# A change to a kernel

A Trainium2 kernel in raw Bass. Each change is traced through the code before it is run; then its result is given, and at the end why.

## The inputs

From the reference program:

~~~python
kernel_name = 'mk_seq_preln_d4_jaxref_r8_07a5ff'
~~~

The reference program's inputs, by name, type and shape:

~~~text
L0_attn_x: float32 [16, 256, 128]
L0_attn_Wqkv: float32 [384, 128]
L0_attn_Wproj: float32 [128, 128]
L0_attn_bproj: float32 [128]
L0_ffn_w_gate: int32 [384, 128]
L0_ffn_w_up: int32 [384, 128]
L0_ffn_w_down: int32 [128, 384]
L1_attn_Wqkv: float32 [128, 384]
L1_attn_bqkv: float32 [384]
L1_attn_Wout: float32 [128, 128]
L1_attn_bout: float32 [128]
L1_ffn_router_w: float32 [16, 128]
L1_ffn_correction_bias: float32 [16]
L1_ffn_gate_w: float32 [16, 128, 32]
L1_ffn_up_w: float32 [16, 128, 32]
L1_ffn_down_w: float32 [16, 32, 128]
L1_ffn_shared_gate_w: float32 [256, 128]
L1_ffn_shared_up_w: float32 [256, 128]
L1_ffn_shared_down_w: float32 [128, 256]
L2_attn_in_proj_w: float32 [128, 128]
L2_attn_conv_w: float32 [128, 1, 4]
L2_attn_conv_b: float32 [128]
L2_attn_W_q: float32 [128, 128]
L2_attn_W_k: float32 [128, 128]
L2_attn_W_v: float32 [128, 128]
L2_attn_W_alpha: float32 [128, 128]
L2_attn_b_alpha: float32 [128]
L2_attn_W_beta: float32 [128, 128]
L2_attn_b_beta: float32 [128]
L2_attn_out_proj_w: float32 [128, 128]
L2_ffn_W1: float32 [512, 128]
L2_ffn_b1: float32 [512]
L2_ffn_W2: float32 [128, 512]
L2_ffn_b2: float32 [128]
L3_attn_Wr: float32 [128, 2]
L3_attn_br: float32 [2]
L3_attn_step_bias: float32 [3]
L3_attn_ln1_g: float32 [128]
L3_attn_ln1_b: float32 [128]
L3_attn_ln2_g: float32 [128]
L3_attn_ln2_b: float32 [128]
L3_attn_ls1: float32 [128]
L3_attn_ls2: float32 [128]
L3_attn_Wqkv: float32 [128, 384]
L3_attn_Wout: float32 [128, 128]
L3_attn_Wgate: float32 [128, 128]
L3_attn_Win_ssm: float32 [128, 256]
L3_attn_conv_w: float32 [128, 1, 4]
L3_attn_conv_b: float32 [128]
L3_attn_Wout_ssm: float32 [128, 128]
L3_attn_Wg: float32 [128, 8]
L3_attn_W1: float32 [8, 128, 256]
L3_attn_W2: float32 [8, 256, 128]
L3_attn_W3: float32 [8, 128, 256]
L3_ffn_router_kernel_DE: float32 [128, 8]
L3_ffn_kernel_gating_EDF: float32 [8, 128, 256]
L3_ffn_kernel_up_EDF: float32 [8, 128, 256]
L3_ffn_kernel_down_EFD: float32 [8, 256, 128]
~~~

## The kernel

This version passes the check below. Parts that the changes do not touch are left out, as marked.

~~~python
from contextlib import ExitStack
import numpy as np
import concourse.bass as bass
from concourse import mybir
F32 = mybir.dt.float32
F32R = mybir.dt.float32r
BF16 = mybir.dt.bfloat16
I32 = mybir.dt.int32
ALU = mybir.AluOpType
ACT = mybir.ActivationFunctionType
AX = mybir.AxisListType
P = 128
BATCH, T, C = 16, 256, 128
TILES = BATCH * T // P
BLK = 512
NBLK = BATCH * T // BLK
H, HD = 16, 8
# ... lines 18 to 39 left out
        self.sem, self.per, self.base = sem, per, base
    def at(self, it, k=None):
# ... lines 42 to 53 left out
class Kernel:
# ... lines 55 to 59 left out
        self.ps = ctx.enter_context(nc.psum_tensor("ps", [P, 8, 512], F32))
# ... lines 61 to 65 left out
        self.scr2 = self.sb("scr2", [P, 9728])
# ... lines 67 to 80 left out
        self.neghalf = self.sb("neghalf", [P, 64])
# ... lines 82 to 87 left out
        self.combine = self.sb("combine", [P, TILES, 16])
        self.small = self.sb("small", [P, 512])
# ... lines 90 to 93 left out
    def sb(self, name, shape, dt=F32):
        return self.ctx.enter_context(self.nc.sbuf_tensor(name, shape, dt))
    def sem(self, name):
        self.nsem += 1
        return self.ctx.enter_context(self.nc.semaphore(name))
    def signals(self, blocks, **per):
        found = {}
        for name, n in per.items():
            if name not in self.events:
                self.events[name] = [self.sem(name), 1 if name in PRIMED else 0]
            sem, base = self.events[name]
            found[name] = Signal(sem, n, base)
            self.events[name][1] = base + n * blocks
        return found
# ... lines 108 to 114 left out
    def carve(self, *shapes, base=None):
        out, at = [], 0
        base = self.scr if base is None else base
        for s in shapes:
            n = int(np.prod(s))
            v = base[:, at:at + n]
            if len(s) == 2:
                v = v.rearrange("p (a b) -> p a b", b=s[1])
            elif len(s) == 3:
                v = v.rearrange("p (a b c) -> p a b c", b=s[1], c=s[2])
            elif len(s) == 4:
                v = v.rearrange("p (a b c d) -> p a b c d", b=s[1], c=s[2], d=s[3])
            out.append(v)
            at += n
        assert at <= base.shape[1], (at, base.shape)
        return out
# ... lines 131 to 144 left out
class Norm:
    def __init__(self, k, tiles, bank, router=None, tail_t=None, scale=None, shift=None, src=None):
        self.k, self.J, self.bank, self.router, self.tail_t = k, tiles, bank, router, tail_t
        self.scale, self.shift, self.src = scale, shift, src
# ... lines 149 to 167 left out
            dve.wait_ge(self.e["turned"].sem, self.e["turned"].at(it - 1))
# ... lines 169 to 198 left out
        ins.then_inc(self.e["turned"].sem, 1)
# ... lines 200 to 209 left out
    def act(self, act, it):
        k = self.k
        act.wait_ge(self.e["turned"].sem, self.e["turned"].at(it))
        src = k.ps[:, self.bank, 0:self.J * P]
# ... lines 214 to 221 left out
        if self.scale is None:
            act.activation(dst, src, ACT.Copy).then_inc(self.e["xt_ready"].sem, 1)
        else:
            act.activation(dst, src, ACT.Identity, bias=self.shift, scale=self.scale).then_inc(self.e["xt_ready"].sem, 1)
# ... lines 226 to 264 left out
def phase_linear_attention(k):
    nc, ps, w, cst = k.nc, k.ps, k.w["l0"], k.w["const"]
# ... lines 267 to 269 left out
    xs, qneg, kneg, phq, phk, vb, bd, ksb, rden, oT, tmp = k.carve(
        (512,), (512,), (4, 128), (512,), (4, 128), (4, 129), (2, 128), (2, 128), (512,), (512,), (4, 128),
        base=k.scr2)
# ... lines 273 to 285 left out
    def pe(pe):
# ... lines 287 to 306 left out
        def late(it, stage):
            if stage == 0:
# ... lines 309 to 314 left out
                ins.then_inc(e["out_ready"].sem, 1)
# ... lines 316 to 325 left out
    def act(act):
        def body(it, late):
            for n, t in enumerate((qneg, kneg)):
                act.wait_ge(e["neg_ready"].sem, e["neg_ready"].at(it, n + 1))
                act.activation(t, t, ACT.Exp).then_inc(e["exp_ready"].sem, 1)
# ... lines 331 to 334 left out
            act.activation(vb[:, :, 0:128].rearrange("p (b t) c -> p b t c", b=2), kpart(128),
                           ACT.Copy).then_inc(e["v_ready"].sem, 1)
            late()
        over_late(act, NBLK, body, lambda it: ln.act(act, it))
    def dve(dve):
        dve.wait_ge(k.arrive["l0"], 16)
        def body(it, late):
# ... lines 342 to 347 left out
            if begun(it):
                dve.wait_ge(e["out_ready"].sem, e["out_ready"].at(it - 1))
# ... lines 350 to 362 left out
        def late(it, stage):
            if stage == 0:
                dve.wait_ge(e["out_ready"].sem, e["out_ready"].at(it))
# ... lines 366 to 371 left out
                dve.tensor_tensor(oT, ps[:, 4, :], rden, ALU.mult).then_inc(e["norm_ready"].sem, 1)
            if stage == 1:
# ... lines 374 to 378 left out
                xb = k.X[:, bass.ts(it, 4), :]
# ... lines 380 to 386 left out
def phase_ffn(k, w, chunks, per_y, func=ACT.Silu, b1=None, comb_t=None, routed=0, comb=None, finish=None, ln=None,
              pre=None, store=None, consts=None):
    nc, ps = k.nc, k.ps
# ... lines 390 to 396 left out
    read, normed, turned, routes = (1, 4, 6, 8) if outs > 1 else (-1, 1, 2, 4)
# ... lines 398 to 548 left out
def tiles4(ap):
    return ap.rearrange("p (j c) -> p j c", c=P)
def row4(ap, n=4):
    return ap.rearrange("p (a c) -> p a c", a=1).broadcast_to([P, n, ap.shape[1]])
# ... lines 553 to 569 left out
def spread_last(ap, m):
    return ap.rearrange("p (n a) -> p n a", a=1).broadcast_to([P, ap.shape[1], m])
def phase_route_groups(k, comb_t):
    nc, ps, cst, w = k.nc, k.ps, k.w["const"], k.w["l1f"]
# ... lines 574 to 577 left out
    def act(act):
        act.wait_ge(e["bounded"].sem, e["bounded"].at(0))
        act.activation(expn, expn, ACT.Exp, scale=-1.0).then_inc(e["score_exp"].sem, 1)
        def body(it):
            act.wait_ge(t["comb_turned"].sem, t["comb_turned"].at(it))
            act.activation(comb_t[0:16, bass.ts(it, BLK)], ps[0:16, 0, :], ACT.Copy).then_inc(t["comb_kept"].sem, 1)
# ... lines 584 to 594 left out
    def pool(pool):
        pool.wait_ge(e["combined"].sem, e["combined"].at(0))
        def body(it):
# ... lines 598 to 600 left out
            pool.tensor_copy(stage, k.combine[:, bass.ts(it, 4), :]).then_inc(t["staged"].sem, 1)
# ... lines 602 to 645 left out
def phase_route_two(k, renormalise):
    cst = k.w["const"]
# ... lines 648 to 652 left out
    def act(act):
        act.wait_ge(e["shifted"].sem, e["shifted"].at(0))
        act.activation(v, v, ACT.Exp).then_inc(e["prob_exp"].sem, 1)
        if soft:
            act.wait_ge(s["gap_ready"].sem, s["gap_ready"].at(0))
            act.activation(pair[:, 0, :], pair[:, 0, :], ACT.Exp).then_inc(s["gap_exp"].sem, 1)
    def dve(dve):
        dve.tensor_reduce(top[:, 0:TILES], k.logits[:, :, 0:8], AX.X, ALU.max)
        dve.drain()
        dve.tensor_tensor(v, k.logits[:, :, 0:8], spread_last(top[:, 0:TILES], 8),
                          ALU.subtract).then_inc(e["shifted"].sem, 1)
# ... lines 664 to 675 left out
        if soft:
            dve.tensor_reduce(pair[:, 1, :], v, AX.X, ALU.max)
            dve.drain()
            dve.tensor_tensor(pair[:, 0, :], pair[:, 1, :], pair[:, 0, :], ALU.subtract).then_inc(s["gap_ready"].sem, 1)
# ... lines 680 to 716 left out
        (2, 4, 256), (2, 4, 256), (2, 4, 256), (2, 256), (2, 2, 4, 32), (2, 2, 128), base=k.scr_r))
class AttentionConstants:
# ... lines 719 to 721 left out
    def sp(self, sp):
# ... lines 723 to 725 left out
        if self.biased:
            for n, src in enumerate(("bq", "bk")):
                for r in range(4):
                    for g in range(4):
                        at = 64 * (g // 2) + 16 * r + g % 2
                        sp.dma_start(bqk[at:at + 15:2, n:n + 1], w[src][32 * g:32 * g + 8, r:r + 1]).then_inc(
# ... lines 732 to 745 left out
        for n, src in enumerate(("wq", "wk")):
# ... lines 747 to 785 left out
    for it in range(n):
# ... lines 787 to 789 left out
def phase_attention(k, name, w, biased, causal, finish, ln):
    nc, ps, cst = k.nc, k.ps, k.w["const"]
# ... lines 792 to 795 left out
    PT, on, oT, tmp = k.carve((2, 4, 512), (2, 128), (256,), (2, 128), base=k.scr)
# ... lines 797 to 808 left out
    def sp(sp):
        for c in range(BATCH):
            for half in range(2):
# ... lines 812 to 816 left out
                for n, dst, parts in ((0, qa, (0, 0, 1, 1)), (1, ka, (2, 3, 2, 3))):
                    for slot in range(4):
                        sp.dma_start(dst[slot:P:4, c % 2, 2 * half:2 * half + 2, :].bitcast(F32),
                                     split[64 * half:64 * half + 64, c % 2, parts[slot], :].bitcast(F32)).then_inc(sig.sem, 16)
    def pool(pool):
        def combined(c, half):
# ... lines 823 to 833 left out
            pool.tensor_tensor(comb[:, half, :, :, 8:16], four, comb[:, half, :, :, 0:8].bitcast(F32),
                               ALU.subtract).then_inc(e["comb_ready"].sem, 1)
# ... lines 836 to 843 left out
    def pe(pe):
# ... lines 845 to 876 left out
        def scores(c, p, turn):
# ... lines 878 to 894 left out
            if turn == 4 and causal:
                for a in range(2):
                    pe.matmul(ps[:, 2 * x + a, 0:P], i100, mnat[:, 0:P], start=False, stop=True, skip_group_check=True)
                    ins = pe.matmul(ps[:, 2 * x + a, 384:512], i100, mnat[:, 384:512], start=False, stop=True,
                                    skip_group_check=True)
                ins.then_inc(e["nat_ready"].sem, 1)
        def values(c, g, kt):
            if kt == 0:
                pe.wait_ge(e["prob_ready"].sem, e["prob_ready"].at(c, 2 * g + 2))
                if g == 0:
                    pe.wait_ge(e["v_kept"].sem, e["v_kept"].at(c))
                    if has(c - 1):
                        pe.wait_ge(e["o_kept"].sem, e["o_kept"].at(c - 1))
# ... lines 908 to 914 left out
        def turn_values(c):
            pe.wait_ge(e["o_kept"].sem, e["o_kept"].at(c))
# ... lines 917 to 922 left out
            ins.then_inc(e["o_turned"].sem, 1)
# ... lines 924 to 1011 left out
    def act(act):
        def exponentials(b, s):
# ... lines 1014 to 1019 left out
            act.activation(PT[:, g % 2, 2 * x:2 * x + 2, :], ps[:, 4:6, :],
                           ACT.Exp).then_inc(e["prob_ready"].sem, 1)
# ... lines 1022 to 1029 left out
        def keep_maxima(c, half):
# ... lines 1031 to 1037 left out
            act.activation(mt[:, half, :], ps[:, 7, 0:256], ACT.Copy).then_inc(e["mt_kept"].sem, 1)
# ... lines 1039 to 1046 left out
        def keep_sums(c):
            act.wait_ge(e["pv_done"].sem, e["pv_done"].at(c))
            if has(c - 1):
                act.wait_ge(e["o_turned"].sem, e["o_turned"].at(c - 1))
            act.activation(ob, ps[:, 6, :], ACT.Copy).then_inc(e["o_kept"].sem, 1)
# ... lines 1052 to 1060 left out
        def keep_logits(c):
            act.wait_ge(ln.e["logits_ready"].sem, ln.e["logits_ready"].at(c))
            n = ln.router.shape[1]
            act.activation(k.logits[:, 2 * c:2 * c + 2, 0:n], ps[:, 7, 256:256 + 2 * n].rearrange("p (j n) -> p j n", n=n),
                           ACT.Copy).then_inc(ln.e["logits_read"].sem, 1)
# ... lines 1066 to 1085 left out
    def dve(dve):
# ... lines 1087 to 1099 left out
        def low(c):
            if has(c - 2):
                dve.wait_ge(here(c, 0).sem, here(c, 0).at(c // 2 - 1))
                dve.wait_ge(here(c, 1).sem, here(c, 1).at(c // 2 - 1))
            dve.wait_ge(e["qk_high"].sem, e["qk_high"].at(c))
            for n in range(2):
                dve.scalar_tensor_tensor(split[:, c % 2, 2 * n + 1, :], ps[:, 7, n * 256:n * 256 + 256], bqk[:, n:n + 1],
                                         split[:, c % 2, 2 * n, :].bitcast(F32), ALU.add,
                                         ALU.subtract).then_inc(e["qk_split"].sem, 1)
        def normalised(c):
            dve.wait_ge(e["o_turned"].sem, e["o_turned"].at(c))
            if has(c - 1):
                dve.wait_ge(e["heads_turned"].sem, e["heads_turned"].at(c - 1))
            turned = ps[:, 7, :].rearrange("p (n a u d) -> p n a u d", a=8, u=2, d=HD)
# ... lines 1114 to 1140 left out
    dve.drain()
def two(ap):
    return ap.rearrange("p (s t) -> p s t", s=2)
def phase_delta_inputs(k, qkv, alpha, beta):
    nc, ps, w = k.nc, k.ps, k.w["l2a"]
# ... lines 1146 to 1152 stand in the diff
            if begun(it):
                pe.wait_ge(e["conv_ready"].sem, e["conv_ready"].at(it - 1))
            pe.matmul(ps[:, 0, :], w["win"], k.XT[:, bass.ts(it, BLK)], start=True,
                      stop=True).then_inc(e["xp_ready"].sem, 1)
            late()
# ... lines 1158 to 1167 left out
    def act(act):
# ... lines 1169 to 1171 left out
            late()
        def late(it):
            act.wait_ge(e["five_ready"].sem, e["five_ready"].at(it))
            act.activation(sq, ps[:, 1:5, 0:256], ACT.Square).then_inc(e["squares"].sem, 1)
            act.wait_ge(e["gates_ready"].sem, e["gates_ready"].at(it))
# ... lines 1177 to 1186 stand in the diff
        def body(it, late):
            dve.wait_ge(e["xp_ready"].sem, e["xp_ready"].at(it))
            conv_taps(dve, two(c), two(ps[:, 0, :]), w["cw"], w["cb"])
            dve.drain().then_inc(e["conv_ready"].sem, 1)
            late()
# ... lines 1192 to 1194 left out
        def late(it):
            dve.wait_ge(e["five_ready"].sem, e["five_ready"].at(it))
            dve.tensor_tensor(gz[:, 1], tiles4(ps[:, 5, :]), row4(w["bb"]), ALU.add)
            dve.wait_ge(e["squares"].sem, e["squares"].at(it))
            dve.tensor_tensor(gz[:, 0], ps[:, 1:5, 384:512], row4(w["ba"]), ALU.add).then_inc(e["gates_ready"].sem, 1)
            dve.tensor_reduce(n2.rearrange("p a b -> p (a b)"), sq.rearrange("p a (b d) -> p (a b) d", d=64), AX.X, ALU.add)
            dve.drain()
            dve.tensor_scalar(n2, n2, 1e-24, None, ALU.max).then_inc(e["norms_ready"].sem, 1)
            dve.wait_ge(e["gates_kept"].sem, e["gates_kept"].at(it))
            dve.tensor_reduce(ab, gz.rearrange("p a j (h d) -> p (a j h) d", d=64), AX.X, ALU.add)
            dve.drain()
            dve.tensor_scalar(alpha[:, bass.ts(it, 4), :], ab[:, 0:8].rearrange("p (j h) -> p j h", h=2), 1.0 / 64, None,
# ... lines 1207 to 1223 stand in the diff
    k.add_phase(pe=pe, act=act, pool=pool, dve=dve)
def phase_decays(k, alpha, la, gam):
    ps, cst = k.ps, k.w["const"]
    e = k.signals(1, clamped=1, logs=1, log_sums=1)
    def dve(dve):
        dve.tensor_scalar(alpha, alpha, 1e-19, None, ALU.max).then_inc(e["clamped"].sem, 1)
    def act(act):
        act.wait_ge(e["clamped"].sem, e["clamped"].at(0))
        act.activation(la, alpha, ACT.Ln).then_inc(e["logs"].sem, 1)
        act.wait_ge(e["log_sums"].sem, e["log_sums"].at(0))
        act.activation(gam, ps[:, 0, 0:128].rearrange("p (a b) -> p a b", a=2), ACT.Exp)
    def pe(pe):
        pe.wait_ge(e["logs"].sem, e["logs"].at(0))
        flat = la.rearrange("p t h -> p (t h)")
        pe.matmul(ps[:, 0, 0:64], cst["upinc"], flat, start=True, stop=True)
        pe.matmul(ps[:, 0, 64:128], cst["gt"], flat, start=True, stop=True).then_inc(e["log_sums"].sem, 1)
    k.add_phase(dve=dve, act=act, pe=pe)
# ... lines 1241 to 1258 stand in the diff
        return 2 * t + h
    def hs(h):
# ... lines 1261 to 1268 stand in the diff
        return slice(4 * it, 4 * it + 4)
    def chunk(ap, c):
# ... lines 1271 to 1347 stand in the diff
            for n in range(4):
                for a in range(2):
                    small(block(2 * hf + 1, n, a), Y0[parts[a], 4 * hf + n, :], eye[parts[a], :], n == 0, (64 * a, 64 * a))
            for n in range(4):
                for a in range(2):
                    ins = small(block(2 * hf + 1, 4 + n, a), eye[parts[a], :], Y0[parts[a], 4 * hf + n, :], False,
                                (64 * a, 64 * a))
            ins.then_inc(e["xy_ready"].sem, 1)
        def apply_low(it, l, hf):
            wait(pe, "xy_kept", it, 2 * (l - 1) + hf + 1)
            if l == 1:
# ... lines 1359 to 1365 stand in the diff
            wait(pe, "lx_masked", it, 2 * (l - 1) + hf + 1)
            for n in range(4):
                for a in range(2 if l < LV - 1 else 1):
                    y = Y0[parts[a], 4 * hf + n, :] if l == 1 else XY[parts[a], hf, 1, n, :]
                    small(block(2 * hf + 1, n, a), y, T1[parts[a], 4 * hf + n, :], False, (64 * a, 64 * a))
            for n in range(4):
                for a in range(2):
                    y = Y0[parts[a], 4 * hf + n, :] if l == 1 else XY[parts[a], hf, 1, n, :]
                    ins = small(block(2 * hf + 1, 4 + n, a), T1[parts[a], 4 * hf + n, :], y, False, (64 * a, 64 * a))
            ins.then_inc(e["xy_ready"].sem, 1)
# ... lines 1376 to 1382 stand in the diff
            wait(pe, "below_kept", it, hf + 1)
            for n in range(4):
                un = 4 * hf + n
                ins = small(block(2 * hf, n, 0), T1[parts[1], un, :], XTm[parts[1], un, 64:128], True, (64, 0), True)
            ins.then_inc(e["corner_ready"].sem, 1)
        def first_values(v):
            wait(pe, "corner_kept", v)
            wait(pe, "out_read", v - 1)
# ... lines 1391 to 1395 left out
        def state(v):
            wait(pe, "u0_kept", v)
            wait(pe, "wkt_ready", v)
            if there(v - 2):
                pe.wait_ge(ln.e["xt_ready"].sem, ln.e["xt_ready"].at(v - 2))
            for b in range(2):
                ins = pe.matmul(ps[:, 7, b * P:(b + 1) * P], wkt[:, b, :], U[:, 2 * b, :], start=True, stop=True)
# ... lines 1403 to 1435 stand in the diff
                ins = pe.matmul(ps[:, 6, t * P:(t + 1) * P], oT[:, t * P:(t + 1) * P], w["wout"], start=True, stop=True)
            ins.then_inc(e["out_ready"].sem, 1)
        def gap(it, n):
            a, v, z = it + 1, it - 1, it - 2
            if there(v):
                if n == 1:
                    first_values(v)
                if n == 2:
                    state(v)
                if n == 3:
# ... lines 1446 to 1466 stand in the diff
            for hf in range(2):
                if there(it - 1):
                    apply_below(it - 1, hf)
                if there(it):
                    deposit(it, hf)
            for hf in range(2):
                if there(it - 1):
# ... lines 1474 to 1482 left out
        for it in range(-1, NBLK + 2):
            window(it)
    def act(act):
        def four(bank, n, rows):
            return ps[rows, bank, 256 * n:256 * n + 256].rearrange("p (n c) -> p n c", c=64)
        def keep_xy(it, l, hf):
            wait(act, "xy_ready", it, 2 * l + hf + 1)
# ... lines 1490 to 1493 left out
            else:
                if hf == 0:
                    wait(act, "u1_ready", it - 1)
                act.activation(XY[parts[0], hf, 0], four(2 * hf + 1, 0, parts[0]), ACT.Copy)
                for a in range(2):
                    ins = act.activation(XTm[parts[a], units(hf), 64 * a:64 * a + 64], four(2 * hf + 1, 1, parts[a]), ACT.Copy)
            ins.then_inc(e["xy_kept"].sem, 1)
        def keep_corner(it, hf):
# ... lines 1502 to 1528 stand in the diff
                ln.act(act, z)
# ... lines 1530 to 1544 stand in the diff
                    keep_xy(it, 0, hf)
            for hf in range(2):
                if there(it - 1):
                    keep_corner(it - 1, hf)
            gap(it, 0)
            for l in range(1, LV):
                for hf in range(2):
                    gap(it, 2 * l - 1 + hf)
                    if there(it):
                        keep_xy(it, l, hf)
        for it in range(-1, NBLK + 3):
            window(it)
    def dve(dve):
# ... lines 1558 to 1561 left out
            dve.tensor_copy(eye[parts[a], :], cst["ident"][parts[a], c])
# ... lines 1563 to 1569 left out
        def mask_level(it, l, hf):
            wait(dve, "lx_ready", it, 2 * (l - 1) + hf + 1)
            if l > 1:
                wait(dve, "xy_ready", it, 2 * (l - 1) + hf + 1)
            else:
                wait(dve, "corner_ready", it - 1, hf + 1)
            dve.tensor_tensor(T1[:, units(hf), :], raw(hf), row4(levels[:, l - 1, :]),
                              ALU.mult).then_inc(e["lx_masked"].sem, 1)
        def keep_below(it, hf):
# ... lines 1579 to 1665 stand in the diff
                        mask_level(it, l, hf)
                    gap(it, 2 * l - 1 + hf)
        for it in range(-1, NBLK + 2):
            window(it)
    k.add_phase(pe=pe, act=act, dve=dve, pool=pool)
def phase_ternary(k, names):
    ps, cst, w = k.ps, k.w["const"], k.w["l2f"]
    e = k.signals(len(names), abs_rows=1, abs_sum=1)
# ... lines 1674 to 1702 left out
def phase_mix_inputs(k, xp, ssm, gate, wsum, rest):
    nc, ps, w, cst = k.nc, k.ps, k.w["l3a"], k.w["const"]
# ... lines 1705 to 1735 left out
    def act(act):
        def body(it):
# ... lines 1738 to 1742 left out
            act.activation(gg, tiles4(ps[:, 2, :]), ACT.Sigmoid).then_inc(e["g_gate"].sem, 1)
# ... lines 1744 to 1792 left out
def eight_layers(nc, dram):
    with ExitStack() as ctx:
        k = Kernel(nc, ctx, dram)
        region = lambda at, n: k.region[:, at:at + n * TILES].rearrange("p (t c) -> p t c", t=TILES)
        X = k.X
        phase_setup(k)
        phase_linear_attention(k)
        def add_y(bias=None):
            def finish(dve, it, acc, tmp, e):
                y = tiles4(k.ps[:, 4, :])
                xb = X[:, bass.ts(it, 4), :]
# ... lines 1804 to 1814 left out
        def add_attention(dve, it, y, tmp, e):
            dve.tensor_tensor(tmp, y, row4(k.w["l1a"]["bout"], 2), ALU.add).then_inc(e["proj_read"].sem, 1)
            dve.drain()
            xb = X[:, bass.ts(it, 2), :]
# ... lines 1819 to 1827 left out
        qkv = region(0, 384)
        heads = lambda at: k.small[:, at:at + 64].rearrange("p (t h) -> p t h", h=2)
        alpha, beta, la = heads(0), heads(64), heads(128)
        gam = k.small[:, 192:320].rearrange("p (a b) -> p a b", a=2)
# ... lines 1832 to 1844 left out
        def blend(dve, it, y, tmp, e):
            tl = bass.ts(it, 2)
            dve.tensor_tensor(tmp, y, gate[:, tl, :], ALU.mult).then_inc(e["proj_read"].sem, 1)
# ... lines 1848 to 1854 left out
        phase_attention(k, "l3a", w, False, False, blend,
                        Norm(k, 2, 7, router=w["wg"], tail_t=tail_t, scale=w["g2"], shift=w["be2"],
                             src=lambda t: xp[:, t, :]))
# ... lines 1858 to 1879 left out
        def last(dve, it, acc, tmp, e):
            xb = X[:, bass.ts(it, 4), :]
# ... lines 1882 to 1892 left out
        block = ctx.enter_context(nc.Block())
# ... lines 1894 to 1908 left out
def phase_twice_normed(k, xp, consts):
    first = k.signals(NBLK, var1_ready=1, rstd1_ready=1)
    w = k.w["l3a"]
    ln = Norm(k, 4, 7, scale=w["g1"], shift=w["be1"], src=lambda t: xp[:, t, :])
    def dve(dve):
        def body(it):
# ... lines 1915 to 1922 left out
            dve.tensor_scalar_add(k.vare[:, :], k.mv[:, :, 1], LN_EPS).then_inc(first["var1_ready"].sem, 1)
            dve.wait_ge(first["rstd1_ready"].sem, first["rstd1_ready"].at(it))
# ... lines 1925 to 1928 left out
            xb = k.X[:, bass.ts(it, 4), :]
# ... lines 1930 to 1933 left out
    def pool(pool):
        def body(it):
            pool.wait_ge(first["var1_ready"].sem, first["var1_ready"].at(it))
            if begun(it):
                pool.wait_ge(ln.e["xn_ready"].sem, ln.e["xn_ready"].at(it - 1))
            pool.tensor_tensor(k.rstd[:, :], k.vare[:, :], k.neghalf[:, 0:4], ALU.pow).then_inc(first["rstd1_ready"].sem, 1)
# ... lines 1940 to 1979 left out
def layout(x):
# ... lines 1981 to 1983 left out
    qkv = g("L0_attn_Wqkv").T
    w["l0"] = dict(wq=qkv[:, 0:128], wkv=qkv[:, 128:384], wproj=g("L0_attn_Wproj").T, bproj=rows(g("L0_attn_bproj")))
    qkv, b = g("L1_attn_Wqkv"), g("L1_attn_bqkv")
# ... lines 1987 to 1989 left out
    flat = lambda m: m.transpose(1, 0, 2).reshape(P, -1)
# ... lines 1991 to 2002 left out
    qkv = g(n + "Wqkv")
# ... lines 2004 to 2034 left out
~~~

## The check

Each version is built for the chip and then run in the instruction-level simulator with its race detector on. The run must end, and the outputs must be finite and agree with the reference within bounds. A version can fail by a data race, a semaphore race, a deadlock, NaN or inf, wrong values, a read of memory that it has not written, or a refusal by the build. The simulator fills memory that was never written with NaN and refuses most reads of bytes that still belong to an earlier tile.

## Change 1, to the kernel above

~~~diff
--- before.py
+++ after.py
@@ -1146,7 +1146,7 @@
     e = k.signals(NBLK, xp_ready=1, conv_ready=1, conv_gate=1, xc_ready=1, five_ready=1, gates_ready=1,
                   gates_kept=1, squares=1, norms_ready=1, inverse_norms=1, five_read=1)
     c, sg, xc, gz, sq, n2, rn, ab = k.carve(
-        (512,), (512,), (512,), (2, 4, 128), (4, 256), (4, 4), (4, 4), (16,))
+        (512,), (512,), (512,), (2, 4, 128), (4, 256), (4, 4), (4, 6), (16,))
     def pe(pe):
         pe.wait_ge(k.arrive["l2a"], 16)
         def body(it, late):
@@ -1177,10 +1177,11 @@
             act.activation(gz, gz, ACT.Sigmoid).then_inc(e["gates_kept"].sem, 1)
         over_late(act, NBLK, body, late)
     def pool(pool):
+        pool.memset(rn[:, :, 4:6], 1.0)
+        pool.drain()
         def body(it):
             pool.wait_ge(e["norms_ready"].sem, e["norms_ready"].at(it))
-            pool.tensor_tensor(rn.rearrange("p a b -> p (a b)"), n2.rearrange("p a b -> p (a b)"), k.neghalf[:, 0:16],
-                               ALU.pow).then_inc(e["inverse_norms"].sem, 1)
+            pool.tensor_tensor(rn[:, :, 0:4], n2, k.neghalf[:, 0:16].rearrange("p (a b) -> p a b", b=4), ALU.pow).then_inc(e["inverse_norms"].sem, 1)
         over(pool, NBLK, body)
     def dve(dve):
         dve.wait_ge(k.arrive["l2a"], 16)
@@ -1207,17 +1208,13 @@
                               ALU.mult)
             dve.tensor_scalar(beta[:, bass.ts(it, 4), :], ab[:, 8:16].rearrange("p (j h) -> p j h", h=2), -1.0 / 64, None,
                               ALU.mult)
-            dve.tensor_scalar(ab[:, 8:16], ab[:, 8:16], 1.0 / 64, None, ALU.mult)
             dve.drain()
             dve.wait_ge(e["inverse_norms"].sem, e["inverse_norms"].at(it))
             for j in range(4):
                 t = it * 4 + j
-                dve.tensor_tensor(qkv[:, t, 0:256].rearrange("p (b d) -> p b d", d=64),
-                                  ps[:, 1 + j, 0:256].rearrange("p (b d) -> p b d", d=64), spread_last(rn[:, j, :], 64),
-                                  ALU.mult)
-                ins = dve.tensor_tensor(qkv[:, t, 256:384].rearrange("p (b d) -> p b d", d=64),
-                                        ps[:, 1 + j, 256:384].rearrange("p (b d) -> p b d", d=64),
-                                        spread_last(ab[:, 8 + 2 * j:10 + 2 * j], 64), ALU.mult)
+                ins = dve.tensor_tensor(qkv[:, t, :].rearrange("p (b d) -> p b d", d=64),
+                                        ps[:, 1 + j, 0:384].rearrange("p (b d) -> p b d", d=64),
+                                        spread_last(rn[:, j, :], 64), ALU.mult)
             ins.then_inc(e["five_read"].sem, 1)
             dve.drain()
         over_late(dve, NBLK, body, late)
@@ -1241,18 +1238,17 @@
 def phase_delta_rule(k, qkv, beta, la, gam):
     nc, ps, cst, w = k.nc, k.ps, k.w["const"], k.w["l2a"]
     LV = 6
-    e = k.signals(NBLK, bk_ready=1, slg_ready=1, ratio_sum=2, ratio_exp=2, ratio_ready=2, qk_turned=4, qk_kept=4,
-                  tri_made=2, low_kept=2, carried_kept=1, qk_made=2, qkt_kept=2, seed_ready=1, xy_ready=2 * LV, xy_kept=2 * LV,
+    e = k.signals(NBLK, sums_ready=1, fade_ready=1, dim_ready=1, ratio_sum=2, ratio_exp=2, ratio_ready=2, qk_turned=4,
+                  qk_kept=4, tri_made=2, tri_kept=4, seed_ready=1, xy_ready=2 * LV, xy_kept=2 * LV,
                   lx_ready=2 * (LV - 1), lx_masked=2 * (LV - 1), below_ready=2, below_kept=2, corner_ready=2,
                   corner_kept=2, wkt_ready=1, u0_ready=1, u0_kept=1, s_ready=1, s_kept=1, carry_ready=1, rhs_ready=1,
-                  qs_kept=1, u1_ready=1, u1_kept=1, o_ready=1, o_kept=1, o_turned=1, oT_kept=1, out_ready=1, out_read=1)
+                  u1_ready=1, u1_kept=1, o_ready=1, oT_kept=1, out_ready=1, out_read=1)
     ln = Norm(k, 4, 7)
-    bk, slg, ratio, low, below = k.carve((4, 128), (8, 128), (8, 128), (2, 8, 64), (2, 8, 64))
-    qkt, Y0, XY, T1, XTm, levels, first, eye, U, S, RQ, O, wkt, kqT, kqc0 = k.carve(
-        (2, 8, 128), (8, 64), (2, 2, 4, 64), (8, 64), (8, 128), (5, 64), (64,), (64,), (4, 128), (2, 128), (2, 2, 128),
-        (4, 128), (2, 128), (4, 3, 128), (2, 2, 128), base=k.scr2)
-    kqc = kqc0, k.combine.rearrange("p t c -> p (t c)").rearrange("p (b n c) -> p b n c", b=2, n=2)
-    oT = O.rearrange("p t c -> p (t c)")
+    slu, ratio, fade, kqo = k.carve((8, 128), (8, 128), (8, 128), (2, 2, 384))
+    tri, Y0, XY, T1, XTm, levels, first, eye, U, S, R, oT, wkt, dim = k.carve(
+        (2, 8, 256), (8, 64), (2, 2, 4, 64), (8, 64), (8, 128), (5, 64), (64,), (64,), (4, 128), (2, 128), (2, 128),
+        (512,), (2, 128), (2, 128), base=k.scr2)
+    kqe = k.combine.rearrange("p t c -> p (t c)").rearrange("p (b c) -> p b c", b=2)
     parts = (slice(0, 64), slice(64, 128))
     masks = k.sem("level_masks"), k.sem("level_turned")
     def unit(t, h):
@@ -1261,8 +1257,6 @@
         return slice(64 * h, 64 * h + 64)
     def units(hf):
         return slice(4 * hf, 4 * hf + 4)
-    def by_head(ap):
-        return ap.rearrange("p (t h) c -> p h t c", h=2)
     def heads(ap):
         return ap.rearrange("p t (h d) -> p t h d", d=64)
     def tl(it):
@@ -1271,77 +1265,82 @@
         return ap.rearrange("p (b c) d -> p c b d", c=2)[:, c]
     def spread_heads(ap, n):
         return ap.rearrange("p t (h a) -> p t h a", a=1).broadcast_to([P, n, 2, 64])
+    def decays(n, v, c):
+        return chunk(gam[:, n, 8 * v:8 * v + 8].rearrange("p (t h) -> p t h", h=2), c)
+    def turned(a, t):
+        return kqe[:, t // 2, :] if t % 2 == 0 else kqo[:, a % 2, t // 2, :]
     def there(it):
         return 0 <= it < NBLK
     def wait(eng, name, it, n=None):
         if there(it):
             eng.wait_ge(e[name].sem, e[name].at(it, n))
     def pool(pool):
+        flat = beta.rearrange("p t h -> p (t h)")
+        pool.tensor_tensor(gam[:, 1], gam[:, 1], flat, ALU.mult)
+        pool.drain()
         def window(it):
             a, p, v, z = it + 2, it + 1, it, it - 2
             if there(z):
                 ln.pool(pool, z)
             if there(a):
                 wait(pool, "qk_turned", a - 1)
-                pool.tensor_tensor(heads(bk), heads(qkv[:, tl(a), 128:256]), spread_heads(beta[:, tl(a), :], 4),
-                                   ALU.mult).then_inc(e["bk_ready"].sem, 1)
+                pool.tensor_tensor(heads(dim), heads(chunk(qkv[:, tl(a), 0:128], 1)), spread_heads(decays(0, a, 1), 2),
+                                   ALU.mult).then_inc(e["dim_ready"].sem, 1)
             if there(v):
                 wait(pool, "s_ready", v - 1)
-                decay = gam[:, 1, 8 * v:8 * v + 8].rearrange("p (t h) -> p t h", h=2)
-                pool.tensor_tensor(heads(wkt), heads(chunk(qkv[:, tl(v), 128:256], 0)),
-                                   spread_heads(decay.rearrange("p (b c) h -> p c b h", c=2)[:, 0], 2),
+                pool.tensor_tensor(heads(wkt), heads(chunk(qkv[:, tl(v), 128:256], 0)), spread_heads(decays(1, v, 0), 2),
                                    ALU.mult).then_inc(e["wkt_ready"].sem, 1)
             if there(p):
-                for h in range(2):
-                    wait(pool, "ratio_exp", p, h + 1)
-                    r = by_head(ratio)[:, h]
-                    pool.tensor_tensor(r, r, row4(cst["upinc"]), ALU.mult).then_inc(e["ratio_ready"].sem, 1)
-                wait(pool, "qk_kept", p)
-                wait(pool, "carry_ready", p - 2)
-                pool.tensor_copy(kqc[p % 2], kqT.rearrange("p (b c) n d -> p c b n d", c=2)[:, 1, :, 1:3, :]).then_inc(
-                    e["carried_kept"].sem, 1)
+                for c in range(2):
+                    wait(pool, "ratio_exp", p, c + 1)
+                    if c == 0:
+                        pool.drain()
+                    pool.tensor_tensor(ratio[:, units(c)], ratio[:, units(c)], fade[:, units(c)],
+                                       ALU.mult).then_inc(e["ratio_ready"].sem, 1)
             if there(a):
                 wait(pool, "ratio_sum", a - 1)
                 logs = la[:, tl(a), :].rearrange("p t h -> p (t h)")
-                pool.tensor_tensor(slg, row4(cst["gt"], 8), spread_last(logs, P), ALU.mult).then_inc(e["slg_ready"].sem, 1)
+                pool.tensor_tensor(slu, row4(cst["upinc"], 8), spread_last(logs, P), ALU.mult).then_inc(e["sums_ready"].sem, 1)
+                pool.drain()
+                rates = beta[:, tl(a), :].rearrange("p t h -> p (t h)")
+                pool.tensor_tensor(fade, row4(cst["upinc"], 8), spread_last(rates, P), ALU.mult)
         for it in range(-2, NBLK + 2):
             window(it)
     def pe(pe):
         pe.transpose(ps[:, 7, 0:P], cst["lvl"][:, 0:P], cst["ident"]).then_inc(masks[1], 1)
         pe.wait_ge(masks[0], 1)
         def ratio_sums(a):
-            wait(pe, "slg_ready", a)
-            for h in range(2):
-                wait(pe, "qkt_kept", a - 1, h + 1)
-                for t in range(4):
-                    ins = pe.matmul(ps[:, 4 + h, t * P:(t + 1) * P], slg[:, unit(t, h), :], cst["upinc"],
-                                    start=True, stop=True)
-                ins.then_inc(e["ratio_sum"].sem, 1)
+            wait(pe, "sums_ready", a)
+            wait(pe, "tri_kept", a - 1)
+            for c in range(2):
+                pe.matmul(ps[:, 4 + c, :], cst["gt"], slu[:, units(c)].rearrange("p u c -> p (u c)"), start=True,
+                          stop=True).then_inc(e["ratio_sum"].sem, 1)
         def turn_qk(a, t):
-            if t == 0:
-                wait(pe, "bk_ready", a)
             if t < 2:
                 wait(pe, "ratio_exp", a, t + 1)
             else:
                 wait(pe, "qk_kept", a, t - 1)
-            for n, src in enumerate((qkv[:, 4 * a + t, 128:256], bk[:, t, :], qkv[:, 4 * a + t, 0:128])):
+            srcs = [qkv[:, 4 * a + t, 128:256], qkv[:, 4 * a + t, 0:128]]
+            if t % 2:
+                wait(pe, "dim_ready", a)
+                srcs.append(dim[:, t // 2, :])
+            for n, src in enumerate(srcs):
                 ins = pe.transpose(ps[:, 4 + t % 2, n * P:(n + 1) * P], src, cst["ident"])
             ins.then_inc(e["qk_turned"].sem, 1)
-        def squares(a, h, n, name):
-            for t in range(4):
-                ins = pe.matmul(ps[:, 4 + h, t * P:(t + 1) * P], kqT[hs(h), t, 0, :], kqT[hs(h), t, 1 + n, :],
-                                start=True, stop=True)
-            ins.then_inc(e[name].sem, 1)
-        def key_square(a, h):
+        def squares(a, c):
             wait(pe, "qk_kept", a)
-            squares(a, h, 0, "tri_made")
-        def query_square(a, h):
-            wait(pe, "low_kept", a, h + 1)
-            squares(a, h, 1, "qk_made")
+            wait(pe, "tri_kept", a, 2 * c)
+            for t in range(2 * c, 2 * c + 2):
+                for h in range(2):
+                    ins = pe.matmul(ps[:, 4 + h, 256 * (t % 2):256 * (t % 2) + 256], turned(a, t)[hs(h), 0:128],
+                                    turned(a, t)[hs(h), 0:256], start=True, stop=True)
+            ins.then_inc(e["tri_made"].sem, 1)
         def block(bank, n, a):
             return ps[parts[a], bank, n * 64:n * 64 + 64]
         def small(out, left, right, start, pos, stop=False):
             return pe.matmul(out, left, right, start=start, stop=stop, tile_position=pos, skip_group_check=True)
+        def low(it, un, a):
+            return tri[parts[a], it % 2, un, 64 * a:64 * a + 64]
         def deposit(it, hf):
             wait(pe, "seed_ready", it)
             wait(pe, "xy_kept", it - 1, 2 * (LV - 1) + hf + 1)
@@ -1359,7 +1358,7 @@
                 wait(pe, "corner_kept", it - 1, hf + 1)
             for n in range(4):
                 for a in range(2):
-                    ins = small(block(2 * hf, n, a), low[parts[a], it % 2, 4 * hf + n, :], XY[parts[a], hf, 0, n, :], True,
+                    ins = small(block(2 * hf, n, a), low(it, 4 * hf + n, a), XY[parts[a], hf, 0, n, :], True,
                                 (64 * a, 64 * a), True)
             ins.then_inc(e["lx_ready"].sem, 1)
         def grow(it, l, hf):
@@ -1376,7 +1375,7 @@
         def apply_below(it, hf):
             wait(pe, "xy_kept", it, 2 * (LV - 1) + hf + 1)
             for n in range(4):
-                ins = small(block(2 * hf, n, 1), below[parts[0], it % 2, 4 * hf + n, :], XY[parts[0], hf, 0, n, :], True,
+                ins = small(block(2 * hf, n, 1), tri[parts[0], it % 2, 4 * hf + n, 64:128], XY[parts[0], hf, 0, n, :], True,
                             (0, 64), True)
             ins.then_inc(e["below_ready"].sem, 1)
         def corner(it, hf):
@@ -1403,33 +1402,27 @@
             ins.then_inc(e["s_ready"].sem, 1)
         def carry(v):
             wait(pe, "s_kept", v)
-            wait(pe, "carried_kept", v)
-            for n in range(2):
-                for b in range(2):
-                    ins = pe.matmul(ps[:, 6, (2 * n + b) * P:(2 * n + b + 1) * P], kqc[v % 2][:, b, n, :],
-                                    S[:, b, :], start=True, stop=True)
+            for b in range(2):
+                ins = pe.matmul(ps[:, 6, b * P:(b + 1) * P], turned(v, 2 * b + 1)[:, 0:128], S[:, b, :], start=True,
+                                stop=True)
             ins.then_inc(e["carry_ready"].sem, 1)
         def second_values(v):
             wait(pe, "rhs_ready", v)
             for b in range(2):
                 for h in range(2):
                     ins = pe.matmul(ps[:, 7, b * P + 64 * h:b * P + 64 * h + 64], XTm[:, unit(2 * b + 1, h), :],
-                                    RQ[:, 0, b, hs(h)], start=True, stop=True)
+                                    R[:, b, hs(h)], start=True, stop=True)
             ins.then_inc(e["u1_ready"].sem, 1)
         def outputs(v):
             wait(pe, "u1_kept", v)
-            wait(pe, "qs_kept", v)
-            wait(pe, "qkt_kept", v)
+            for b in range(2):
+                pe.matmul(ps[:, 6, (2 * b + 1) * P:(2 * b + 2) * P], S[:, b, :], turned(v, 2 * b + 1)[:, 256:384],
+                          start=(b == 0), stop=False, skip_group_check=True)
             for t in range(4):
                 for h in range(2):
-                    ins = pe.matmul(ps[:, 6, t * P + 64 * h:t * P + 64 * h + 64], qkt[:, v % 2, unit(t, h), :],
-                                    U[:, t, hs(h)], start=True, stop=True)
+                    ins = pe.matmul(ps[hs(h), 6, t * P:(t + 1) * P], U[:, t, hs(h)], tri[:, v % 2, unit(t, h), 128:256],
+                                    start=False, stop=False, tile_position=(0, 64 * h), skip_group_check=True)
             ins.then_inc(e["o_ready"].sem, 1)
-        def turn_outputs(v):
-            wait(pe, "o_kept", v)
-            for t in range(4):
-                ins = pe.transpose(ps[:, 7, t * P:(t + 1) * P], O[:, t, :], cst["ident"])
-            ins.then_inc(e["o_turned"].sem, 1)
         def project(v):
             wait(pe, "oT_kept", v)
             for t in range(4):
@@ -1446,21 +1439,20 @@
                     carry(v)
                 if n == 5:
                     second_values(v)
-                if n == 6:
+                if n == 7:
                     outputs(v)
-                if n == 7:
-                    turn_outputs(v)
                 if n == 9:
                     project(v)
             if there(a):
                 if n == 0:
                     ratio_sums(a)
-                if 2 <= n <= 5:
+                if n in (2, 3):
                     turn_qk(a, n - 2)
-                if n in (7, 8):
-                    key_square(a, n - 7)
-                if n in (9, 10):
-                    query_square(a, n - 9)
+                if n == 4:
+                    turn_qk(a, 2)
+                    turn_qk(a, 3)
+                if n in (6, 8):
+                    squares(a, (n - 6) // 2)
             if there(z) and n == 10:
                 ln.pe(pe, z)
         def window(it):
@@ -1502,27 +1494,29 @@
             wait(act, "corner_ready", it, hf + 1)
             act.activation(XTm[parts[0], units(hf), 64:128], four(2 * hf, 0, parts[0]),
                            ACT.Copy).then_inc(e["corner_kept"].sem, 1)
-        def ratios(a, h):
-            wait(act, "ratio_sum", a, h + 1)
-            wait(act, "qkt_kept", a - 1)
-            act.activation(by_head(ratio)[:, h], tiles4(ps[:, 4 + h, :]), ACT.Exp).then_inc(e["ratio_exp"].sem, 1)
+        def ratios(a, c):
+            wait(act, "ratio_sum", a, c + 1)
+            wait(act, "tri_kept", a - 1)
+            act.activation(ratio[:, units(c)].rearrange("p u c -> p (u c)"), ps[:, 4 + c, :],
+                           ACT.Exp).then_inc(e["ratio_exp"].sem, 1)
         def keep_qk(a, t):
             wait(act, "qk_turned", a, t + 1)
             if t == 0:
-                wait(act, "qk_made", a - 1)
-                wait(act, "carried_kept", a - 1)
-            act.activation(kqT[:, t].rearrange("p n c -> p (n c)"), ps[:, 4 + t % 2, 0:384],
-                           ACT.Copy).then_inc(e["qk_kept"].sem, 1)
+                wait(act, "tri_made", a - 1)
+            if t == 1:
+                wait(act, "o_ready", a - 2)
+            n = 384 if t % 2 else 256
+            act.activation(turned(a, t), ps[:, 4 + t % 2, 0:n], ACT.Copy).then_inc(e["qk_kept"].sem, 1)
         def keep_values(v, c):
             name = "u%d_" % c
             wait(act, name + "ready", v)
             if c == 0:
                 wait(act, "o_ready", v - 1)
             act.activation(chunk(U, c), tiles4(ps[:, 6 + c, 0:256]), ACT.Copy).then_inc(e[name + "kept"].sem, 1)
-        def keep_turned(v):
-            wait(act, "o_turned", v)
+        def keep_outputs(v):
+            wait(act, "o_ready", v)
             wait(act, "out_ready", v - 1)
-            act.activation(oT, ps[:, 7, :], ACT.Copy).then_inc(e["oT_kept"].sem, 1)
+            act.activation(oT, ps[:, 6, :], ACT.Copy).then_inc(e["oT_kept"].sem, 1)
         def gap(it, n):
             a, v, z = it + 1, it - 1, it - 3
             if n == 0 and there(z):
@@ -1530,15 +1524,18 @@
             if there(a):
                 if n in (1, 2):
                     ratios(a, n - 1)
-                if 3 <= n <= 6:
-                    keep_qk(a, n - 3)
+                if n == 3:
+                    keep_qk(a, 0)
+                    keep_qk(a, 1)
+                if n in (4, 5):
+                    keep_qk(a, n - 2)
             if there(v):
                 if n == 1:
                     keep_values(v, 0)
                 if n == 6:
                     keep_values(v, 1)
                 if n == 8:
-                    keep_turned(v)
+                    keep_outputs(v)
         def window(it):
             for hf in range(2):
                 if there(it):
@@ -1579,87 +1576,62 @@
             wait(dve, "below_ready", it, hf + 1)
             wait(dve, "xy_ready", it, 2 * (LV - 1) + hf + 1)
             dve.tensor_copy(T1[parts[1], units(hf), :], raw(hf)[parts[1]]).then_inc(e["below_kept"].sem, 1)
-        def triangles(a, h):
-            wait(dve, "tri_made", a, h + 1)
-            wait(dve, "ratio_ready", a, h + 1)
+        def triangles(a, c):
+            wait(dve, "tri_made", a, c + 1)
+            wait(dve, "ratio_ready", a, c + 1)
             wait(dve, "below_ready", a - 2)
-            lt, rt = tiles4(ps[:, 4 + h, :]), by_head(ratio)[:, h]
-            for s in range(2):
-                c = slice(64 * s, 64 * s + 64)
-                dve.tensor_tensor(by_head(low[:, a % 2])[parts[s], h], lt[parts[s], :, c], rt[parts[s], :, c], ALU.mult)
-            dve.tensor_tensor(by_head(below[:, a % 2])[parts[0], h], lt[parts[0], :, 64:128], rt[parts[0], :, 64:128],
-                              ALU.mult).then_inc(e["low_kept"].sem, 1)
+            wait(dve, "o_ready", a - 2)
+            for h in range(2):
+                one_head = lambda ap: ap.rearrange("p (t h) c -> p h t c", h=2)[:, h]
+                out = one_head(tri[:, a % 2, units(c)]).rearrange("p t (n c) -> p t n c", n=2)
+                decay = one_head(ratio[:, units(c)]).rearrange("p t (n c) -> p t n c", n=1).broadcast_to([P, 2, 2, P])
+                dve.tensor_tensor(out, ps[:, 4 + h, :].rearrange("p (t n c) -> p t n c", t=2, n=2), decay,
+                                  ALU.mult).then_inc(e["tri_kept"].sem, 1)
         def seeds(a):
             wait(dve, "xy_ready", a - 1, 4)
             dve.drain()
-            dve.tensor_tensor(Y0, low[:, a % 2], row4(first, 8), ALU.mult)
+            for s in range(2):
+                dve.tensor_tensor(Y0[parts[s]], tri[parts[s], a % 2, :, 64 * s:64 * s + 64],
+                                  row4(first, 8)[parts[s]], ALU.mult)
             dve.drain()
             dve.tensor_tensor(Y0, Y0, row4(eye, 8), ALU.add).then_inc(e["seed_ready"].sem, 1)
-        def query_triangle(a, h):
-            wait(dve, "qk_made", a, h + 1)
-            wait(dve, "o_ready", a - 2)
-            dve.tensor_tensor(by_head(qkt[:, a % 2])[:, h], tiles4(ps[:, 4 + h, :]), by_head(ratio)[:, h],
-                              ALU.mult).then_inc(e["qkt_kept"].sem, 1)
         def keep_state(v):
             wait(dve, "s_ready", v)
-            wait(dve, "carry_ready", v - 1)
+            wait(dve, "o_ready", v - 1)
             dve.tensor_tensor(S, tiles4(ps[:, 7, 0:256]), row4(cst["bd64"], 2), ALU.mult).then_inc(e["s_kept"].sem, 1)
-        def carried(v, n):
-            decay = gam[:, 0, 8 * v:8 * v + 8].rearrange("p (t h) -> p t h", h=2)
-            if n == 0:
-                wait(dve, "carry_ready", v)
-                wait(dve, "u1_ready", v - 1)
-            ins = dve.tensor_tensor(heads(RQ[:, n]), heads(tiles4(ps[:, 6, 256 * n:256 * n + 256])),
-                                    spread_heads(decay.rearrange("p (b c) h -> p c b h", c=2)[:, 1], 2), ALU.mult)
-            if n == 0:
-                dve.drain()
-                dve.tensor_tensor(RQ[:, 0], chunk(qkv[:, tl(v), 256:384], 1), RQ[:, 0],
-                                  ALU.add).then_inc(e["rhs_ready"].sem, 1)
-            else:
-                ins.then_inc(e["qs_kept"].sem, 1)
-        def keep_outputs(v):
-            wait(dve, "o_ready", v)
-            wait(dve, "out_ready", v - 1)
-            o4 = tiles4(ps[:, 6, :])
-            dve.tensor_copy(chunk(O, 0), chunk(o4, 0))
-            dve.tensor_tensor(chunk(O, 1), chunk(o4, 1), RQ[:, 1], ALU.add)
-            dve.drain().then_inc(e["o_kept"].sem, 1)
-        def add_rows(v):
+        def carried(v):
+            wait(dve, "carry_ready", v)
+            wait(dve, "u1_ready", v - 1)
+            dve.tensor_tensor(heads(R), heads(tiles4(ps[:, 6, 0:256])), spread_heads(decays(0, v, 1), 2), ALU.mult)
+            dve.drain()
+            dve.tensor_tensor(R, chunk(qkv[:, tl(v), 256:384], 1), R, ALU.add).then_inc(e["rhs_ready"].sem, 1)
+        def subtract_rows(v):
             wait(dve, "out_ready", v)
             xb = k.X[:, tl(v), :]
-            dve.tensor_tensor(xb, xb, tiles4(ps[:, 6, :]), ALU.add)
+            dve.tensor_tensor(xb, xb, tiles4(ps[:, 6, :]), ALU.subtract)
             dve.drain().then_inc(e["out_read"].sem, 1)
         def gap(it, n):
             a, v, z = it + 1, it - 1, it - 2
-            if n == 0:
-                if there(it):
-                    query_triangle(it, 1)
             if n == 1 and there(z):
                 ln.stats(dve, z)
             if there(v):
                 if n == 2:
                     keep_state(v)
-                if n in (3, 4):
-                    carried(v, n - 3)
+                if n == 3:
+                    carried(v)
             if n == 5 and there(z):
                 ln.normalise(dve, z)
-            if there(v):
-                if n == 6:
-                    keep_outputs(v)
             if there(a):
-                if n in (7, 8):
-                    triangles(a, n - 7)
+                if n in (6, 8):
+                    triangles(a, (n - 6) // 2)
                 if n == 9:
                     seeds(a)
-                if n == 10:
-                    query_triangle(a, 0)
             if there(v) and n == 10:
-                add_rows(v)
+                subtract_rows(v)
         def window(it):
             for hf in range(2):
                 if there(it - 1):
                     keep_below(it - 1, hf)
-            gap(it, 0)
             for l in range(1, LV):
                 for hf in range(2):
                     if there(it):
~~~

### Trace

1. The hunks in order.
 - `carve` in `phase_delta_inputs`: `rn` grows from (4, 4) to (4, 6).
 - Pool: memset of `rn[:, :, 4:6]` to 1.0 and a drain, then the pow into `rn[:, :, 0:4]`.
 - DVE: the scaling of `ab[:, 8:16]` goes, and one 384-column multiply per tile writes q, k and v into `qkv`.
 - `phase_delta_rule`: new signals (`sums_ready`, `dim_ready`, `tri_kept=4`), and new buffers `slu`, `fade`, `kqo`, `tri`, `R`, `dim`, `kqe`.
 - Pool: `gam[:, 1]` times `beta`; then `dim`, `wkt`, `ratio` times `fade`, `slu`.
 - PE: `ratio_sums`, `turn_qk`, `squares` in banks 4 and 5; `carry` and a transposed `outputs` in bank 6; gap numbers move.
 - ACT: `ratios`, `keep_qk`, `keep_outputs` with new waits and gap numbers.
 - DVE: `triangles`, `seeds`, `carried`, `subtract_rows`.

2. Space. `scr2`: 4096+512+1024+512+1024+320+64+64+512+256+256+512+256+256 = 9664, within 9728. `scr`: 1024+1024+1024+1536 = 4608, equal to the old 512+4·1024. `kqe` takes 32·16 = 512 columns of `combine` as (2, 256). All fit.

3. The inputs phase. Are all six columns of `rn` written before DVE reads them? Columns 4:6 come from the memset, drained before the loop; 0:4 come from the pow, whose increment of `inverse_norms` DVE awaits. The 384 columns are six groups of 64, matching `spread_last(rn[:, j, :], 64)`. v is now left without beta.

4. Is the algebra still consistent? `beta` holds the factor -1/64, so it is negative. `fade` multiplies each source row of the triangle by its beta, and `gam[:, 1]` takes the same factor for `wkt`. The unknown is therefore the value before beta: R is v plus the decayed carry, with S negated. Outputs come out negated too, and `subtract_rows` subtracts them. The signs agree.

5. First reads of `gam` on Pool. `phase_decays` ends with an ACT Exp into `gam` without an increment, and Pool now reads it at the start of the next phase. The old Pool code read `la` and `beta` at once with no printed wait, so the left-out phase switch must separate phases. Whether that switch drains ACT is in left-out lines, so this stays undecided.

6. Bank 6 in `outputs`. `start=(b == 0)` clears the has-written bits of the whole bank in all four quadrants. For b=1 the columns have clear bits and are overwritten. The eight later matmuls with `start=False` then add on odd t and overwrite on even t. This is an idiom on the Trainium skill's PSUM page for groups that share a bank and quadrant while open: only the first matmul issued there carries the clear. The DVE read of columns 0:256 precedes through `rhs_ready`, `u1_ready`, `u1_kept`. The columns are correct.

7. Banks 4 and 5. `ratio_sums(a)` waits `tri_kept` of a-1; `turn_qk` t=0, 1 wait for `ratio_exp`; t=2 waits `qk_kept` 1 and t=3 waits `qk_kept` 2. `squares` waits `qk_kept(a)` and `tri_kept` at (a, 2c). The body of `at` is left out, so the treatment of k=0 is not seen; the plain reading is the end of the previous block.

8. Reuse of `kqo`. `turned(a, t)` for odd t is `kqo[:, a % 2, t // 2, :]`, two buffers by block parity. The readers are `squares(a)`, `carry(v)` and `outputs(v)`. ACT guards the overwrite in `keep_qk`: `if t == 1: wait(act, "o_ready", a - 2)`. That protects the bytes. The question is whether ACT can ever get past it.

9. ACT's place in the schedule: `a, v, z = it + 1, it - 1, it - 3`, and `if n == 3:` runs `keep_qk(a, 0)` then `keep_qk(a, 1)`. So a-2 = it-1 = v: ACT at gap 3 of window `it` waits for `o_ready` of the v of that same window.
 - it=-1: a=0, a-2=-2, no wait. it=0: a=1, a-2=-1, no wait.
 - it=1: a=2, a-2=0, `there(0)` holds, and ACT waits for the first `o_ready` increment.
 - A middle window, it=4: a=5, waits for block 3, which is v=3.
 - it=6: a=7, the last such wait, for block 5. NBLK = 16·256/512 = 8.

10. Who increments `o_ready` for block 0? Only `outputs(v)` on PE, at `if n == 7` with `a, v, z = it + 1, it - 1, it - 2`, so in window it=1, gap 7. Its first line is `wait(pe, "u1_kept", v)`. `u1_kept` comes only from ACT's `keep_values(v, 1)`, at `if n == 6`, with v = it-1 = 0, also in window it=1. In ACT's program gap 6 follows gap 3, because the window loop calls `gap(it, 2 * l - 1 + hf)` with rising n. The Trainium skill's page on PSUM gives ScalarE as a strict FIFO queue, so gap 6 cannot overtake the blocked wait.

11. Could an earlier increment satisfy it? `o_ready` has one increment per block, and `outputs(0)` is the first call, since v=-1 at it=0 fails `there(v)`. The wait for block 0 therefore needs that very increment. PE is caught even sooner: at gap 4, `turn_qk(2, 3)` waits for `qk_kept` 2 of block 2, which is the increment of the blocked `keep_qk(2, 1)`. The cycle is ACT gap 3, PE gap 7, ACT gap 6, closed on every schedule.

12. The neighbouring new waits. DVE `triangles(a, 0)` at gap 6 also waits for `o_ready` of a-2 = v. PE reaches gap 7 without that triangle, so this one alone need not block; `keep_state` waits for block v-1, already past. The old code waited for `carry_ready` of p-2 on Pool, which `carry` at PE gap 3 met without Pool's later work; the new guard moved to ACT, whose own later copy is needed.

13. Weighing. The `gam` ordering and `at(a, 0)` rest on unseen lines. The ACT cycle in window it=1 is certain from printed lines, with block 2 never getting its odd transposes kept. The forecast is that the run stops with ACT and PE waiting on each other.

Verdict before the run: it deadlocks (chance of passing: 4 in 100).

### Result

The version deadlocked.

~~~text
DeadlockException: Deadlock detected!
simulate(): machine quiescent with 18 timeline(s) still parked — deadlock:
  core 0 I-13624: parked on SemWait { wait: SyncWait { sync_type: semaphore, id: 215, ant_name: Some("o_ready"), wait_mode: sem_ge_imm, wait_value: Some(1), wait_reg: None }, receive_overhead_ns: 8 }
  core 0 I-17031: parked on SemWait { wait: SyncWait { sync_type: semaphore, id: 200, ant_name: Some("lx_ready"), wait_mode: sem_ge_imm, wait_value: Some(15), wait_reg: None }, receive_overhead_ns: 11 }
  core 0 I-20559: parked on SemWait { wait: SyncWait { sync_type: semaphore, id: 193, ant_name: Some("qk_turned"), wait_mode: sem_ge_imm, wait_value: Some(12), wait_reg: None }, receive_overhead_ns: 35 }
[cut]
~~~

## Trying a fix

Steps 9 to 11 found it. `o_ready` at 1 is ACT's wait in `keep_qk(2, 1)`; `qk_turned` at 12 is Pool's for block 2, `lx_ready` at 15 is DVE's `mask_level`. The rest is cut. Only the `dim` transposes live until `outputs`, so they need a third slot.

~~~diff
--- before.py
+++ after.py
@@ -1245,5 +1245,5 @@
                   u1_ready=1, u1_kept=1, o_ready=1, oT_kept=1, out_ready=1, out_read=1)
     ln = Norm(k, 4, 7)
-    slu, ratio, fade, kqo = k.carve((8, 128), (8, 128), (8, 128), (2, 2, 384))
+    slu, ratio, fade, kqo, dimT = k.carve((8, 128), (8, 128), (8, 128), (2, 2, 256), (3, 2, 128))
     tri, Y0, XY, T1, XTm, levels, first, eye, U, S, R, oT, wkt, dim = k.carve(
         (2, 8, 256), (8, 64), (2, 2, 4, 64), (8, 64), (8, 128), (5, 64), (64,), (64,), (4, 128), (2, 128), (2, 128),
@@ -1417,5 +1417,5 @@
             wait(pe, "u1_kept", v)
             for b in range(2):
-                pe.matmul(ps[:, 6, (2 * b + 1) * P:(2 * b + 2) * P], S[:, b, :], turned(v, 2 * b + 1)[:, 256:384],
+                pe.matmul(ps[:, 6, (2 * b + 1) * P:(2 * b + 2) * P], S[:, b, :], dimT[:, v % 3, b, :],
                           start=(b == 0), stop=False, skip_group_check=True)
             for t in range(4):
@@ -1505,7 +1505,9 @@
                 wait(act, "tri_made", a - 1)
             if t == 1:
-                wait(act, "o_ready", a - 2)
-            n = 384 if t % 2 else 256
-            act.activation(turned(a, t), ps[:, 4 + t % 2, 0:n], ACT.Copy).then_inc(e["qk_kept"].sem, 1)
+                wait(act, "carry_ready", a - 2)
+                wait(act, "o_ready", a - 3)
+            if t % 2:
+                act.activation(dimT[:, a % 3, t // 2, :], ps[:, 5, 256:384], ACT.Copy)
+            act.activation(turned(a, t), ps[:, 4 + t % 2, 0:256], ACT.Copy).then_inc(e["qk_kept"].sem, 1)
         def keep_values(v, c):
             name = "u%d_" % c
~~~

`carry` of block a-2 precedes `turn_qk(a, 1)` on PE in gap 3, and `outputs` of a-3 lies in the previous window, so neither wait needs later ACT work. `scr` grows to 3072+1024+768 = 4864, which `phase_attention` already carves there. What remains is the risk of faults the deadlock hid, such as DVE's wait for `o_ready` in gap 6. Chance of passing: 77 in 100.

The patched version passed the check.

The run confirms that the cycle is gone and that the enlarged `scr` fits; the patched version was not run on a chip. The patch cures the fault. It gives up 256 more columns of `scr` and a second copy for each odd tile. Its `o_ready` wait for a-3 repeats that of `keep_values(v, 0)`.

## Why change 1 failed

A wait on an in-order queue must not need an increment that depends on work issued later on that queue. This follows from the code and from the strict FIFO that the Trainium skill's page on PSUM gives ScalarE. Before the change, `carry` was the last reader of the parity buffers `kqc`, for keys and queries alike, and Pool's wait for `carry_ready` guarded them. A chip would hang too.

The trace in hindsight. Steps 9 and 10 decided it, and step 11 named the PE stop. Step 12 weighs the DVE wait of `triangles(a, 0)` by itself and holds: the patched version keeps that wait and passes. Step 5 (`gam` ordering) and step 7 (`at` with k=0) rested on left-out lines; the patched version leaves both unchanged and passes, so the check raises neither, while the chip side of step 5 is not settled.

To carry over. When a buffer-reuse wait is put on an in-order queue, find the increment's producer and check that it needs nothing issued later on that same queue, directly or through other engines, with the block offsets worked out.
